# Second-layernorm variance of the untouched-node bulk rows moved from the vector engine to the scalar engine, with a centred bias row and derived means

A Trainium2 kernel in raw Bass, reviewed for correctness before it was run.

## The reference

~~~python
import numpy as np
import jax
import jax.numpy as jnp
def _softmax(x, axis=-1):
    return jax.nn.softmax(x, axis=axis)
def _gelu(x):
    return jax.nn.gelu(x, approximate=True)
def _silu(x):
    return jax.nn.silu(x)
def _sigmoid(x):
    return jax.nn.sigmoid(x)
def _layernorm(x, axis=-1, eps=1e-05):
    m = jnp.mean(x, axis=axis, keepdims=True)
    v = jnp.var(x, axis=axis, keepdims=True)
    return (x - m) / jnp.sqrt(v + eps)
def _scatter_add(tgt, idx, src, axis=0):
    return tgt.at[idx].add(src)
def _segment_sum(src, seg, n):
    return jax.ops.segment_sum(src, seg, n)
kernel_name = 'mk_gnn_resnorm_d2_gnn_r64_2f5480'
def setup_inputs(seed: int=0):
    np.random.seed(seed)
    _w = jnp.asarray
    def _rec_inputs():
        import jax
        import jax.numpy as jnp
        _gk = jax.random.key(seed)
        x = -0.0008691 + 1 * jax.random.normal(jax.random.fold_in(_gk, 1), (50000, 128), jnp.float32)
        src = jax.random.randint(jax.random.fold_in(_gk, 2), (12500,), 0, 50000, jnp.int32)
        dst = jax.random.randint(jax.random.fold_in(_gk, 3), (12500,), 0, 50000, jnp.int32)
        _o = jnp.argsort(dst, stable=True)
        src = src[_o]
        dst = dst[_o]
        edge_attr_128 = -8.513e-05 + 0.999844 * jax.random.normal(jax.random.fold_in(_gk, 12), (12500, 128), jnp.float32)
        edge_type_8 = jax.random.randint(jax.random.fold_in(_gk, 14), (12500,), 0, 8, jnp.int32)
        return (x, src, dst, edge_attr_128, edge_type_8)
    x, src, dst, edge_attr_128, edge_type_8 = _rec_inputs()
    def _L0_gnn_setup():
        import jax, jax.numpy as jnp
        import numpy as np
        N_NODES = 10000
        N_EDGES = 10000
        D = 128
        key = jax.random.key(seed)
        ks = jax.random.split(key, 10)
        sc = 1.0 / np.sqrt(D)
        return {'node_features': jax.random.normal(ks[0], (N_NODES, D), jnp.float32), 'edge_features': jax.random.normal(ks[1], (N_EDGES, D), jnp.float32), 'src': jax.random.randint(ks[2], (N_EDGES,), 0, N_NODES), 'dst': jax.random.randint(ks[3], (N_EDGES,), 0, N_NODES), 'W_node': jax.random.normal(ks[4], (D, D), jnp.float32) * sc, 'b_node': jnp.zeros((D,), jnp.float32), 'W_edge': jax.random.normal(ks[5], (D, D), jnp.float32) * sc, 'b_edge': jnp.zeros((D,), jnp.float32), 'W_msg': jax.random.normal(ks[6], (D, D), jnp.float32) * sc, 'b_msg': jnp.zeros((D,), jnp.float32)}
    _L0_gnn_all = _L0_gnn_setup()
    _L0_gnn_in = {k: v for k, v in _L0_gnn_all.items() if k in ('W_node', 'b_node', 'W_edge', 'b_edge', 'W_msg', 'b_msg')}
    del _L0_gnn_all
    def _L1_gnn_setup():
        import jax, jax.numpy as jnp
        import numpy as np
        N_NODES = 50000
        N_EDGES = 500000
        F_DIM = 128
        N_REL = 8
        N_LAYERS = 2
        NEG_SLOPE = 0.2
        def _segment_softmax(logits, seg, num_segments):
            m = jax.ops.segment_max(logits, seg, num_segments=num_segments)
            m = jax.lax.stop_gradient(m)
            e = jnp.exp(logits - m[seg])
            denom = jax.ops.segment_sum(e, seg, num_segments=num_segments)
            return e / (denom[seg] + 1e-16)
        def _rgat_layer(h, src, dst, edge_type, W, q, k, b):
            n = h.shape[0]
            xw = jnp.einsum('nf,rfg->rng', h, W)
            out_j = xw[edge_type, src]
            out_i = xw[edge_type, dst]
            logits = jax.nn.leaky_relu((out_i @ q + out_j @ k)[:, 0], NEG_SLOPE)
            alpha = _segment_softmax(logits, dst, n)
            agg = jax.ops.segment_sum(alpha[:, None] * out_j, dst, num_segments=n)
            return agg + b
        key = jax.random.key(seed)
        ks = jax.random.split(key, 6)
        x = jax.random.normal(ks[0], (N_NODES, F_DIM), dtype=jnp.float32)
        edge_index = jax.random.randint(ks[1], (2, N_EDGES), 0, N_NODES)
        edge_type = jax.random.randint(ks[2], (N_EDGES,), 0, N_REL)
        W = jax.random.normal(ks[3], (N_LAYERS, N_REL, F_DIM, F_DIM), dtype=jnp.float32) * (1.0 / np.sqrt(F_DIM)).astype(np.float32)
        att_q = jax.random.normal(ks[4], (N_LAYERS, F_DIM, 1), dtype=jnp.float32) * 0.1
        att_k = jax.random.normal(ks[5], (N_LAYERS, F_DIM, 1), dtype=jnp.float32) * 0.1
        bias = jnp.zeros((N_LAYERS, F_DIM), dtype=jnp.float32)
        return {'x': x, 'W': W, 'att_q': att_q, 'att_k': att_k, 'bias': bias, 'edge_index': edge_index, 'edge_type': edge_type}
    _L1_gnn_all = _L1_gnn_setup()
    _L1_gnn_in = {k: v for k, v in _L1_gnn_all.items() if k in ('W', 'att_q', 'att_k', 'bias')}
    del _L1_gnn_all
    return {'x': x, 'src': src, 'dst': dst, 'edge_attr_128': edge_attr_128, 'edge_type_8': edge_type_8, 'L0_gnn_W_node': _L0_gnn_in['W_node'], 'L0_gnn_b_node': _L0_gnn_in['b_node'], 'L0_gnn_W_edge': _L0_gnn_in['W_edge'], 'L0_gnn_b_edge': _L0_gnn_in['b_edge'], 'L0_gnn_W_msg': _L0_gnn_in['W_msg'], 'L0_gnn_b_msg': _L0_gnn_in['b_msg'], 'L1_gnn_W': _L1_gnn_in['W'], 'L1_gnn_att_q': _L1_gnn_in['att_q'], 'L1_gnn_att_k': _L1_gnn_in['att_k'], 'L1_gnn_bias': _L1_gnn_in['bias']}
def reference(x, src, dst, edge_attr_128, edge_type_8, L0_gnn_W_node, L0_gnn_b_node, L0_gnn_W_edge, L0_gnn_b_edge, L0_gnn_W_msg, L0_gnn_b_msg, L1_gnn_W, L1_gnn_att_q, L1_gnn_att_k, L1_gnn_bias):
    import jax
    import jax.numpy as jnp
    def _L0_gnn_ref(node_features, edge_features, src, dst, W_node, b_node, W_edge, b_edge, W_msg, b_msg):
        import jax, jax.numpy as jnp
        import numpy as np
        N_NODES = 10000
        N_EDGES = 10000
        D = 128
        h = node_features @ W_node.T + b_node
        e = edge_features @ W_edge.T + b_edge
        msg = h[src] + e
        msg = msg @ W_msg.T + b_msg
        n = node_features.shape[0]
        s = jax.ops.segment_sum(msg, dst, num_segments=n)
        deg = jax.ops.segment_sum(jnp.ones(dst.shape, msg.dtype), dst, num_segments=n)
        return s / jnp.maximum(deg, 1.0)[:, None]
    def _L1_gnn_ref(x, W, att_q, att_k, bias, edge_index, edge_type):
        import jax, jax.numpy as jnp
        import numpy as np
        N_NODES = 50000
        N_EDGES = 500000
        F_DIM = 128
        N_REL = 8
        N_LAYERS = 2
        NEG_SLOPE = 0.2
        def _segment_softmax(logits, seg, num_segments):
            m = jax.ops.segment_max(logits, seg, num_segments=num_segments)
            m = jax.lax.stop_gradient(m)
            e = jnp.exp(logits - m[seg])
            denom = jax.ops.segment_sum(e, seg, num_segments=num_segments)
            return e / (denom[seg] + 1e-16)
        def _rgat_layer(h, src, dst, edge_type, W, q, k, b):
            n = h.shape[0]
            xw = jnp.einsum('nf,rfg->rng', h, W)
            out_j = xw[edge_type, src]
            out_i = xw[edge_type, dst]
            logits = jax.nn.leaky_relu((out_i @ q + out_j @ k)[:, 0], NEG_SLOPE)
            alpha = _segment_softmax(logits, dst, n)
            agg = jax.ops.segment_sum(alpha[:, None] * out_j, dst, num_segments=n)
            return agg + b
        src, dst = (edge_index[0], edge_index[1])
        h = x
        for l in range(W.shape[0]):
            h = _rgat_layer(h, src, dst, edge_type, W[l], att_q[l], att_k[l], bias[l])
            h = jax.nn.relu(h)
        return h
    edge_index = jnp.stack([src, dst])
    x = _layernorm(x + _L0_gnn_ref(x, edge_attr_128, src, dst, L0_gnn_W_node, L0_gnn_b_node, L0_gnn_W_edge, L0_gnn_b_edge, L0_gnn_W_msg, L0_gnn_b_msg), axis=-1)
    x = _layernorm(x + _L1_gnn_ref(x, L1_gnn_W, L1_gnn_att_q, L1_gnn_att_k, L1_gnn_bias, edge_index, edge_type_8), axis=-1)
    return x
_drawn_inputs = setup_inputs
def setup_inputs(seed=0):
    import zlib
    import numpy as np
    out = dict(_drawn_inputs(seed))
    spreads = {'L0_gnn_b_node': (0.0, 0.293),
     'L0_gnn_b_edge': (0.0, 0.289),
     'L0_gnn_b_msg': (0.0, 0.268),
     'L1_gnn_bias': (0.0, 0.1)}
    factors = {'L1_gnn_att_q': 51.166, 'L1_gnn_att_k': 45.233}
    for name, (base, spread) in spreads.items():
        noise = np.random.default_rng([zlib.crc32(name.encode()), seed]).standard_normal(out[name].shape)
        drawn = base * np.exp(spread * noise) if base else spread * noise
        out[name] = jnp.asarray(drawn.astype(out[name].dtype))
    for name, factor in factors.items():
        out[name] = (out[name] * factor).astype(out[name].dtype)
    return out
~~~

## The kernel before

This version passed the check below.

Parts that the change does not touch are left out, as marked.

~~~python
from contextlib import ExitStack
import concourse.bass as bass
from concourse import mybir
ALU = mybir.AluOpType
ACT = mybir.ActivationFunctionType
AX = mybir.AxisListType
F32 = mybir.dt.float32
BF16 = mybir.dt.bfloat16
I32 = mybir.dt.int32
U8 = mybir.dt.uint8
P = 128
EPS = 1e-5
SLOPE = 0.2
BIG = 1.0e30
SKIP = 1.0e6
G = 7
class Tally:
    def __init__(self, eng, sem):
        self.eng, self.sem, self.n = eng, sem, 0
    def of(self, ins):
        ins.then_inc(self.sem, 1)
        self.n += 1
        return ins
    def wait(self, n=None):
        self.eng.wait_ge(self.sem, self.n if n is None else n)
    def step(self, ins):
        self.of(ins)
        self.wait()
def graph_layers(nc, x, src, dst, ea, typ, w_node, b_node, w_edge, b_edge, w_msg, b_msg, w_rel, att_q,
                 att_k, bias, out):
    N, D = x.shape
    E = src.shape[0]
    R = w_rel.shape[1]
    TL = -(-E // P)
    NG = TL // G
    EP = P * TL
    QF, LAST = E // P, E % P
    GD = G * D
    HALVES = ((0, 512), (512, GD))
    SL = TL
    SC = SL // 2
    assert SL == 2 * SC
    FULL, REST = E // SL, E % SL
    assert D == P and TL % G == 0 and NG % 2 == 0 and QF == TL - 1 and 0 < LAST < P
    assert FULL == P - 1 and 0 < REST < SL
    BR = 10
    BC = N // P // BR
    BREM = N - BC * BR * P
    assert BREM <= P and (N // P) % BR == 0
    SLOTS = 3
    K_A = 3
    K_H = [K_A + NG, K_A + NG + 1 + 13]
    K_M = [K_H[0] + 1, K_H[1] + 2]
    K_E = [K_H[1], BC + 1]
    END = NG * (R - 1)
    TURN = [0] + [5 * g - 1 - max(0, g - NG + 3) for g in range(1, NG)]
    HA = 8
    N0 = (TURN[HA - 1] + 4, TURN[NG - 1] + 4)
    PIECES = 8
    STORE = [n + 2 * (PIECES - 1) for n in N0]
    SUMS = [STORE[0] + 5 + 4 * g for g in range(HA)]
    for g in range(HA, NG):
        SUMS.append(max(SUMS[-1] + 4, STORE[1] + 5, (g + 1) * (R - 1) + (4 if g < NG - 1 else 2)))
    SPARE = HA - 1
    SPREAD = [max(STORE[g >= HA], (g + 1) * (R - 1)) for g in range(NG - 1)]
    SPREAD.append(max(STORE[1], SUMS[SPARE]) + 1)
    REFILLS = [g for g in range(NG) if g != SPARE] + [SPARE]
    SLOTS_ALL = SUMS[-1] + 10
    CARRIES = ("keys", "turn", "turn", "max", None, "sum", "whole", None)
    GS = G + G % 2
    W = 2 * BR + 2 * GS
    XD, XS = 2 * BR, 2 * BR + GS
    assert BR % 2 == 0
    assert 0 < K_E[1] - K_M[1] < NG and SUMS[HA] > STORE[1] + 2
    x1_table = nc.dram_tensor("x1_table", (EP, D), F32).ap()
    h1_table = nc.dram_tensor("h1_table", (EP, D), F32).ap()
    typ_rows = nc.dram_tensor("typ_rows", (TL, P), U8).ap()
    same_rows = nc.dram_tensor("same_rows", (TL, P), U8).ap()
    alpha_rows = nc.dram_tensor("alpha_rows", (TL, P), F32).ap()
    with ExitStack() as ctx:
        def sb(name, shape, dt=F32):
            return ctx.enter_context(nc.sbuf_tensor(name, shape, dt))
        def sem(name):
            return ctx.enter_context(nc.semaphore(name))
# ... lines 85 to 98 left out
        carryB = sb("carryB", [TL, TL])
        relu_row = sb("relu_row", [P, 2, P])
        turn = sb("turn", [P, P + 1])
        far = sb("far", [1, TL])
# ... lines 103 to 105 left out
        bcol = sb("bcol", [P, 8])
        first = sb("first", [P, 2])
        tail = sb("tail", [P, 1])
        skip = sb("skip", [P, 1])
        keep = sb("keep", [TL, 2])
        epsc = sb("epsc", [P, 1])
        srcI = sb("srcI", [P, TL], I32)
        dstG = sb("dstG", [P, TL], I32)
        outI = sb("outI", [P, TL], I32)
        posI = sb("posI", [P, TL], I32)
        src1 = sb("src1", [P, TL])
        rcpC = sb("rcpC", [P, TL])
        same, nxt, pre, suf, gate, rcp, qR, t0, keyed = (sb("r_" + n, [TL, P]) for n in
                                                          ("same", "next", "pre", "suf", "gate", "rcp", "q", "t0", "keyed"))
        lg_a, fm_a, mx_a = (sb("r_" + n, [P, P]) for n in ("lg", "fm", "m"))
        colbf = sb("colbf", [P, 2, 2, SC + 1], BF16)
        st = sb("st", [P, 2, W, 3])
        sd = sb("sd", [P, 2, W])
        rs = sb("rs", [P, 2, W])
        nm = sb("nm", [P, 2, W])
        ps_y = ctx.enter_context(nc.psum_tensor("ps_y", [P, 2, 1024], F32))
        ps_t = ctx.enter_context(nc.psum_tensor("ps_t", [P, 1024], F32))
        ps_k = ctx.enter_context(nc.psum_tensor("ps_k", [P, 512], F32))
        ps_s = ctx.enter_context(nc.psum_tensor("ps_s", [P, 512], F32))
        ident = identS[:, 1:P + 1]
        m_node, m_edge = mixed[:, 0, :], mixed[:, 1, :]
        hot = mixed[0:TL].rearrange("p a b -> p (a b)").bitcast(U8).rearrange("p (r e) -> p r e", e=P)
        lg, fm, mx = (a[0:TL, :] for a in (lg_a, fm_a, mx_a))
        lgC, fmC, mxC = (a[:, 0:TL] for a in (lg_a, fm_a, mx_a))
        k8c = opT[:, 1, 0:TL * R].rearrange("p (t r) -> p t r", r=R)
        kcol = opT[:, 1, TL * R:TL * R + TL]
        S0 = 6 * G
        def scr(n, width=1):
            return xd[:, S0 + n:S0 + n + width, :].rearrange("p a b -> p (a b)")
        srcR, typR, dstR, prevR, nextR = (scr(n)[0:TL, :].bitcast(I32) for n in range(5))
        dstS, aboveS, diffS, lowS = (scr(5 + n)[:, 0:SL].bitcast(I32) for n in range(4))
        srcF, dstF, outF = (scr(9 + n)[0:TL, :] for n in range(3))
        w_sm = scr(12, 3).rearrange("p (a b) -> p a b", a=3)
        w_mT = scr(15)
# ... lines 145 to 152 left out
        hits = wr[:, 0:4, :].rearrange("p a b -> p (a b)").bitcast(BF16)[:, 0:G * SC].rearrange("p (t c) -> p t c", c=SC)
        def slot(c):
            b = c % SLOTS
            return stage[:, b * BR * D:(b + 1) * BR * D].rearrange("p (r d) -> p r d", d=D)
# ... lines 157 to 162 left out
        def masked(n):
            return work[:, n % 3, :] if n % 3 < 2 else opT[:, 0, :]
        def alpha_home(g):
            return cols_of(xs, SPARE if g == NG - 1 else g)
        def back(t):
            return ps_s[:, t * P:(t + 1) * P] if t < 4 else ps_k[:, (t - 4) * P:(t - 3) * P]
        def wide(ap, n):
            return ap.unsqueeze(2).to_broadcast([ap.shape[0], ap.shape[1], n])
        def mid(ap, n):
            return ap.unsqueeze(1).to_broadcast([ap.shape[0], n, ap.shape[1]])
        src_in = sem("src_in"); idx_in = sem("idx_in"); par_in = sem("par_in"); w0_in = sem("w0_in"); w1_in = sem("w1_in")
        ea_in = [sem(f"ea_in{c}") for c in range(NG // 2)]
        flags_out = sem("flags_out"); srcB_in = sem("srcB_in")
        typB_in = [sem(f"typB_in{u}") for u in range(2)]
        sameB_in = [sem(f"sameB_in{u}") for u in range(2)]
        bulk_in = [sem(f"bulk_in{b}") for b in range(SLOTS)]
        bulk_out = [sem(f"bulk_out{b}") for b in range(SLOTS)]
        xs_in = [[sem(f"xs_in{j}{u}") for u in range(2)] for j in range(3)]
        xd_in = [sem(f"xd_in{u}") for u in range(2)]
        tab_out = [[sem(f"tab_out{j}{u}") for u in range(2)] for j in range(2)]
        rows_out = sem("rows_out")
        skips = sem("skips"); consts = sem("consts"); fills = sem("fills")
        src_f = sem("src_f"); src_T = sem("src_T"); src_r = sem("src_r"); flags_f = sem("flags_f")
        dst_f = sem("dst_f"); dst_T = sem("dst_T"); dst_r = sem("dst_r")
        diag_r = sem("diag_r"); diag_p = sem("diag_p"); deg_r = sem("deg_r"); deg_T = sem("deg_T")
        wmT_p = sem("wmT_p"); wmT_s = sem("wmT_s"); wrT_p = sem("wrT_p"); wrT_s = sem("wrT_s")
        bsum_r = sem("bsum_r"); mix_p = sem("mix_p"); mix_s = sem("mix_s"); c_r = sem("c_r")
        wqk_p = sem("wqk_p"); wqk_s = sem("wqk_s"); prol_d = sem("prol_d")
        pro = sem("dve_steps")
        b_sum = sem("b_sum"); b_sd = sem("b_sd"); b_rs = sem("b_rs"); b_norm = sem("b_norm")
        p_step = sem("p_step"); p_row = sem("p_row"); p_ready = sem("p_ready")
        a_T = sem("a_T"); a_Ts = sem("a_Ts"); a_msg = sem("a_msg"); a_ys = sem("a_ys"); a_scan = sem("a_scan")
        a_norm = sem("a_norm")
        x_T = sem("x_T"); x_used = sem("x_used")
        f_sum = sem("f_sum"); f_sd = sem("f_sd"); f_rs = sem("f_rs")
        f_rows = [sem(f"f_rows{j}") for j in range(3)]
        f_q = [sem(f"f_q{j}") for j in range(2)]; f_qs = [sem(f"f_qs{j}") for j in range(2)]
        q_T = sem("q_T"); q_used = sem("q_used")
        cy_in = sem("cy_in"); cy_ps = sem("cy_ps")
        w_diff = sem("w_diff")
        m_T = [sem(f"m_T{j}") for j in range(2)]; m_Ts = [sem(f"m_Ts{j}") for j in range(2)]
        m_mask = [sem(f"m_mask{j}") for j in range(2)]; m_used = [sem(f"m_used{j}") for j in range(2)]
        m_ys = [sem(f"m_ys{j}") for j in range(2)]
        k_s = [sem(f"k_s{j}") for j in range(2)]; k_c = [sem(f"k_c{j}") for j in range(2)]
        s_arg = [sem(f"s_arg{j}") for j in range(2)]; s_exp = [sem(f"s_exp{j}") for j in range(2)]
        s_alpha = [sem(f"s_alpha{j}") for j in range(2)]
        al_out = sem("al_out"); al_in = [sem(f"al_in{g}") for g in range(NG)]
        g_mul = [sem(f"g_mul{j}") for j in range(2)]
        g_scan = [sem(f"g_scan{j}") for j in range(2)]; g_act = [sem(f"g_act{j}") for j in range(2)]
# ... lines 212 to 222 left out
        BLOCKS = ((0, Q16), (Q16, QF))
        WHOLE = ((0, 112), (112, FULL))
        N_IDX = 4 + 3 + 3 + 3 + 3 + 2
        N_PAR = 15
        block = ctx.enter_context(nc.Block())
        @block.sync
        def _(sp):
            def load_rows(dest, v, s):
                for lo, hi in BLOCKS:
                    sp.dma_start(dest[lo:hi, :], v[lo * P:hi * P].rearrange("(t p) -> t p", p=P)).then_inc(s, 16)
                sp.dma_start(dest[QF:TL, 0:LAST], v[QF * P:E].unsqueeze(0)).then_inc(s, 16)
            def src_spread(g):
# ... lines 235 to 246 left out
            def edges(c):
                t0_, t1_ = 2 * c * G, min(2 * (c + 1) * G, QF)
                sp.dma_start(ys[:, t0_:t1_, :], ea[t0_ * P:t1_ * P].rearrange("(t p) d -> p t d", p=P)).then_inc(ea_in[c], 16)
                if t1_ == QF:
                    sp.dma_start(ys[0:LAST, QF, :], ea[QF * P:E]).then_inc(ea_in[c], 16)
                    sp.dma_start(ys[LAST:P, QF, :], ea[0:P - LAST]).then_inc(ea_in[c], 16)
            def bulk_step(k):
                b = (k - 1) % SLOTS
                sp.wait_ge(b_norm, k)
                sp.dma_start(o_bulk[:, (k - 1) * BR:k * BR, :], slot(b)).then_inc(bulk_out[b], 16)
                if k + SLOTS - 1 > BC:
                    return
                sp.wait_ge(bulk_out[b], 16 * ((k - 1) // SLOTS + 1))
                if k + SLOTS - 1 == BC:
                    sp.dma_start(slot(b)[0:BREM, 0, :], x[BC * BR * P:N]).then_inc(bulk_in[b], 16)
                    return
                c = k + SLOTS - 1
                sp.dma_start(slot(b), x_bulk[:, c * BR:(c + 1) * BR, :]).then_inc(bulk_in[b], 16)
            load_rows(srcR, src, src_in)
            sp.dma_start(srcR[QF:TL, LAST:P], src[0:P - LAST].unsqueeze(0)).then_inc(src_in, 16)
# ... lines 267 to 272 left out
            for lo, hi in BLOCKS:
                sp.dma_start(nextR[lo:hi, :], dst[lo * P + 1:hi * P + 1].rearrange("(t p) -> t p", p=P)).then_inc(idx_in, 16)
            sp.dma_start(nextR[QF:TL, 0:LAST - 1], dst[QF * P + 1:E].unsqueeze(0)).then_inc(idx_in, 16)
            for lo, hi in WHOLE:
                sp.dma_start(dstS[lo:hi, :], dst[lo * SL:hi * SL].rearrange("(p t) -> p t", t=SL)).then_inc(idx_in, 16)
            sp.dma_start(dstS[FULL:P, 0:REST], dst[FULL * SL:E].unsqueeze(0)).then_inc(idx_in, 16)
            for lo, hi in WHOLE:
                sp.dma_start(aboveS[lo + 1:hi + 1, :], dst[lo * SL:hi * SL].rearrange("(p t) -> p t", t=SL)).then_inc(idx_in, 16)
            load_rows(typR, typ, idx_in)
            sp.dma_start(typR[QF:TL, LAST:P], typ[0:P - LAST].unsqueeze(0)).then_inc(idx_in, 16)
            edges(0)
            for c in range(2):
                sp.dma_start(slot(c), x_bulk[:, c * BR:(c + 1) * BR, :]).then_inc(bulk_in[c], 16)
            sp.wait_ge(flags_f, 1)
            sp.dma_start(typ_rows, typ8).then_inc(flags_out, 16)
# ... lines 288 to 293 left out
            for c in range(2, SLOTS):
                sp.dma_start(slot(c), x_bulk[:, c * BR:(c + 1) * BR, :]).then_inc(bulk_in[c], 16)
            for k in range(1, K_A):
                bulk_step(k)
# ... lines 298 to 339 left out
            for j in range(2):
                for k in range(K_H[j], K_M[j]):
                    bulk_step(k)
                for n in range(SLOTS_ALL):
# ... lines 344 to 355 left out
                    if g < NG and r == R - 1:
# ... lines 357 to 360 left out
                        if j == 1 and K_M[j] + g == K_E[j]:
                            sp.wait_ge(b_norm, BC + 1)
                            sp.dma_start(out[BC * BR * P:N], slot(BC)[0:BREM, 0, :]).then_inc(bulk_out[BC % SLOTS], 16)
                    if j == 0 and n == END:
                        sp.wait_ge(m_used[0], END)
                        sp.dma_start(wr[:], w_rel[1].rearrange("r f g -> f r g")).then_inc(w1_in, 16)
        @block.gpsimd
        def _(pool):
# ... lines 369 to 381 left out
            nc.gpsimd.affine_select(out=identS[:], in_=identS[:], compare_op=ALU.not_equal, fill=1.0, base=1,
                                    pattern=[[-1, P + 2]], channel_multiplier=1).then_inc(consts, 1)
            def gather(g, buf, table, idx, sems, bound=None, first=None):
                u = g % 2
                if g >= 2:
# ... lines 387 to 443 left out
            for j in range(2):
# ... lines 445 to 447 left out
                for g in range(NG):
                    pool.wait_ge((a_norm, refill)[j], g + 1 if j == 0 else REFILLS.index(g) + 1)
                    gather(g, xs, (x1_table, h1_table)[j], posI, xs_in[j + 1], EP - 1)
            for b in range(SLOTS):
                pool.wait_ge(bulk_out[b], 16 * len(range(b, BC + 1, SLOTS)))
            for g in range(NG):
                pool.wait_ge(f_rows[2], g + 1)
                for t in range(g * G, g * G + G):
                    if g == NG - 1:
                        pool.wait_ge(f_rows[2], t - g * G + NG)
                    nc.gpsimd.indirect_dma_start(
                        out=out, out_offset=bass.IndirectOffsetOnAxis(ap=outI[:, t:t + 1], axis=0),
                        in_=xd[:, t, :], in_offset=None, bounds_check=N - 1, oob_is_err=False).then_inc(rows_out, 16)
            pool.wait_ge(rows_out, 16 * TL)
        @block.tensor
        def _(pe):
# ... lines 464 to 470 left out
            pe.wait_ge(diag_r, 1)
            pe.matmul(ps_k[0:TL, P:P + 2 * TL], ones[0:TL, 0:TL], diags, start=True, stop=True).then_inc(diag_p, 1)
            pe.wait_ge(par_in, 16 * N_PAR)
            pe.transpose(ps_t[:, 0:P], w_sm[:, 0, :], ident).then_inc(wmT_p, 1)
# ... lines 475 to 480 left out
            pe.wait_ge(bsum_r, 1)
            pe.matmul(ps_t[:, 3 * P:3 * P + 1], w_mT, bcol[:, 2:3], start=True, stop=True).then_inc(mix_p, 1)
            uses = [0]
            def carry_product(mat, rhs, n):
                uses[0] += 1
                pe.wait_ge(cy_in, uses[0])
                pe.matmul(ps_s[0:TL, 0:n], mat[:], rhs, start=True, stop=True).then_inc(cy_ps, 1)
            def carry_turn():
                uses[0] += 1
# ... lines 490 to 522 left out
            def messages(g):
                if g % 2 == 0:
                    pe.wait_ge(ea_in[g // 2], 16 if g < NG - 2 else 48)
                turn_group(ys, g)
                pe.wait_ge(a_Ts, turned[0])
# ... lines 528 to 536 left out
            def rows_scores(g):
                pe.wait_ge(f_rows[0], g + 1)
                turn_group(xd, g)
                pe.wait_ge(x_used, min(g + 2, NG))
                query_scores(0, g, a_Ts, turned[0])
            pe.wait_ge(wrT_s, 1)
# ... lines 543 to 574 left out
            def layer(j):
# ... lines 576 to 631 left out
                for n in range(SLOTS_ALL):
# ... lines 633 to 653 left out
                    if n == STORE[1] + 1:
                        uses[0] += 1
                        pe.wait_ge(cy_in, uses[0])
                        pe.matmul(ps_s[:, 0:1], ident[0:TL, HA * G - 1:HA * G].to_broadcast([TL, P]), keep[:, 1:2],
                                  start=True, stop=True).then_inc(cy_ps, 1)
            for j in range(2):
                layer(j)
        @block.scalar
        def _(act):
# ... lines 663 to 674 left out
            for j in range(2):
                act.dma_start(bcol[:, 5 + j:6 + j], bias[j].unsqueeze(1)).then_inc(par_in, 16)
                act.dma_start(relu_row[:, j, :], bias[j:j + 1, :].to_broadcast([P, D])).then_inc(par_in, 16)
                act.dma_start(qk[:, j, 0:1], att_q[j]).then_inc(par_in, 16)
                act.dma_start(qk[:, j, 1:2], att_k[j]).then_inc(par_in, 16)
            act.dma_start(w_all, w_rel.rearrange("l r f g -> f (l r) g")).then_inc(par_in, 16)
            act.wait_ge(wmT_p, 1)
            copy(w_mT, ps_t[:, 0:P]).then_inc(wmT_s, 1)
            act.wait_ge(wrT_p, 1)
            copy(wT[:, 0:R, :], ps_y[:, 0, :].rearrange("p (a b) -> p a b", b=P))
            copy(wT[:, R:2 * R, :], ps_y[:, 1, :].rearrange("p (a b) -> p a b", b=P)).then_inc(wrT_s, 1)
            act.wait_ge(mix_p, 1)
            copy(m_node, ps_t[:, P:2 * P]).then_inc(mix_s, 1)
            copy(m_edge, ps_t[:, 2 * P:3 * P]).then_inc(mix_s, 1)
            def root(k, lo, hi):
                h = k % 2
                return a.activation(sd[:, h, lo:hi], st[:, h, lo:hi, 2], ACT.Sqrt, bias=epsc[:, 0:1], scale=1.0 / D)
            def bulk_norm(k, rows=range(BR)):
                h = k % 2
                for r in rows:
                    n = BR + r
                    ins = a.activation(slot(k - 1)[:, r, :], slot(k - 1)[:, r, :], ACT.Identity,
                                       bias=nm[:, h, n:n + 1], scale=rs[:, h, n:n + 1])
                if rows[-1] == BR - 1:
                    ins.then_inc(b_norm, 1)
            def bulk_step(k, first=True):
                act.wait_ge(b_sum, k + 1)
                root(k, 0 if first else BR, 2 * BR).then_inc(b_sd, 1)
                act.wait_ge(b_rs, k + 1)
                bulk_norm(k)
            def norm_rows(buf, g, h, o, done, each=False):
                for t in range(G):
                    ins = a.activation(buf[:, g * G + t, :], buf[:, g * G + t, :], ACT.Identity,
                                       bias=nm[:, h, o + t:o + t + 1], scale=rs[:, h, o + t:o + t + 1])
                    if each or t == G - 1:
                        ins.then_inc(done, 1)
            def query_scores_out(j, g):
                out_of_psum(grp(q8c, g), ps_k[:, 3 * P:3 * P + G * R].rearrange("p (t r) -> p t r", r=R), f_q[j], g + 1, f_qs[j])
            turned = [0]
            def turned_out(o):
                turned[0] += 1
                out_of_psum(o, ps_t[:, 0:GD], a_T, turned[0], a_Ts)
            def messages_out(g):
                act.wait_ge(a_msg, g + 1)
                a.activation(cols_of(ys, g), ps_y[:, 0, 0:GD], ACT.Identity, bias=bcol[:, 4:5]).then_inc(a_ys, 1)
            act.wait_ge(wqk_p, 1)
            copy(wqk[:], ps_k[:, 0:4 * R].rearrange("p (a c) -> p c a", c=2)).then_inc(wqk_s, 1)
            act.wait_ge(c_r, 1)
            turned_out(opT[:, 0, :])
            act.wait_ge(b_sum, 1)
            root(0, 0, BR).then_inc(b_sd, 1)
            turned_out(opT[:, 1, :])
            messages_out(0)
            for k in range(1, K_A):
                bulk_step(k)
            for g in range(NG + 1):
                k = K_A + g - 1
# ... lines 732 to 737 left out
                if g:
                    act.wait_ge(b_rs, k + 1)
                if g == NG:
                    norm_rows(xd, g - 1, h, XD, f_rows[0])
# ... lines 742 to 749 left out
                if g:
                    turned_out(cols_of(ys, g - 1))
                    bulk_norm(k, range(BR // 2, BR))
                    norm_rows(xs, g - 1, h, XS, a_norm)
                if g < NG:
                    act.wait_ge(b_sum, k + 2)
                    root(k + 1, 0, W).then_inc(b_sd, 1)
            query_scores_out(0, NG - 1)
            for j in range(2):
# ... lines 759 to 762 left out
                def products_out(g):
                    out_of_psum(cols_of(ys, g), ps_y[:, g % 2, 0:GD], m_used[j], (g + 1) * (R - 1), m_ys[j])
                for k in range(K_H[j], K_M[j] - 1):
                    bulk_step(k)
                def relu_sums(g):
                    act.wait_ge(g_scan[j], g + 1)
                    a.activation(cols_of(ys, g), cols_of(ys, g), ACT.Relu, bias=bcol[:, 5 + j:6 + j]).then_inc(g_act[j], 1)
                def fill(g):
                    copy(grp(xs, g), mid(relu_row[:, 0, :], G)).then_inc(refill, 1)
                def h1_out(g):
                    act.wait_ge(g_T[0], g + 1)
                    copy(cols_of(ys, g), ps_t[:, 0:GD]).then_inc(f_rows[1], 1)
                    copy(grp(q8c, g), ps_t[:, GD:GD + G * R].rearrange("p (t r) -> p t r", r=R)).then_inc(f_qs[1], 1)
                def last_norm(g):
                    act.wait_ge(f_sum, g + 1)
                    root(g, XD, XD + G).then_inc(f_sd, 1)
                    act.wait_ge(f_rs, g + 1)
                    norm_rows(xd, g, g % 2, XD, f_rows[2], each=g == NG - 1)
                k = K_M[j] - 1
                act.wait_ge(b_sum, k + 1)
                root(k, 0, 2 * BR).then_inc(b_sd, 1)
                act.wait_ge(b_rs, k + 1)
                bulk_norm(k)
                rows_T(0)
                for n in range(SLOTS_ALL):
                    g, r = n // (R - 1), n % (R - 1) + 1
                    k = K_M[j] + g
                    if k < K_E[j] and r == 4:
                        act.wait_ge(b_sum, k + 1)
                        root(k, 0, 2 * BR).then_inc(b_sd, 1)
                    if k < K_E[j] and r in (6, 7):
                        if r == 6:
                            act.wait_ge(b_rs, k + 1)
                        bulk_norm(k, range((r - 6) * BR // 2, (r - 5) * BR // 2))
                    for s in range(NG):
                        if TURN[s] + 2 == n:
                            keys_out(s)
                        if s and TURN[s] == n:
                            rows_T(s)
                        if SUMS[s] == n:
                            relu_sums(s)
                        if j == 0 and SUMS[s] + 3 == n:
                            h1_out(s)
                            if s not in (SPARE, NG - 1):
                                fill(s)
                        if j == 1 and SUMS[s] + 6 == n:
                            last_norm(s)
                    for half in range(2):
                        if n == N0[half] + 8:
                            act.wait_ge(s_arg[j], half + 1)
                            ins = a.activation(lg, lg, ACT.Exp)
                            if half:
                                ins = a.activation(keep[:, 0:1], keep[:, 0:1], ACT.Exp)
                            ins.then_inc(s_exp[j], 1)
                    if j == 1 and r == R - 1 and k == K_E[j]:
                        bulk_step(BC + 1, first=False)
                    if n < END and r == R - 1:
                        products_out(g)
                if j == 0:
# ... lines 822 to 825 left out
        def _(dve):
            v = nc.vector
            T = Tally(dve, pro)
            STT, TT, TS = v.scalar_tensor_tensor, v.tensor_tensor, v.tensor_scalar
# ... lines 830 to 863 left out
            T.step(TS(diags[:, TL:2 * TL], ident[0:TL, 0:TL], suf[:, 0:1], None, ALU.mult))
            dve.sem_inc(diag_r, 1)
            def spread_steps(g):
                dve.wait_ge(srcB_in, 16 * (g + 1 if g < NG - 1 else g + 2))
                T.of(TS(stepT[:, 0, :], srcB, first[:, 0:1], None, ALU.is_ge))
                T.wait()
                TS(stepT[:, 1, :], srcB, first[:, 1:2], None, ALU.is_ge).then_inc(p_step, 1)
            spread_steps(0)
            T.of(TS(gate[:], same[:], 1.0, BIG, ALU.subtract, ALU.mult))
            T.of(scan(t0[:], same[:], ones[0:TL, :], 0.0, ALU.mult, ALU.add))
            dve.wait_ge(diag_p, 1)
            T.of(v.memset(spread[:, 0:1], 0.0))
            T.of(v.memset(spread[:, 2 * TL + 1:2 * TL + 2], 0.0))
            T.of(v.tensor_copy(spread[:, 1:2 * TL + 1], ps_k[0:TL, P:P + 2 * TL]))
            T.step(TS(far[0:1, :], ps_k[0:1, P:P + TL], 1.0, BIG, ALU.subtract, ALU.mult))
            T.of(scan(carryF[:], spread[:, 0:TL], identS[0:TL, 0:TL], 0.0, ALU.mult, ALU.add))
            T.step(scan(carryB[:, ::-1], spread[:, TL + 2:2 * TL + 2][:, ::-1], identS[0:TL, 2:TL + 2][:, ::-1],
                        0.0, ALU.mult, ALU.add))
            uses = [0]
            def hand_over():
                uses[0] += 1
                dve.sem_inc(cy_in, 1)
            def take():
                dve.wait_ge(cy_ps, uses[0])
            def carried():
                hand_over()
                take()
            dve.wait_ge(par_in, 16 * N_PAR)
            T.of(TT(bcol[:, 2:3], bcol[:, 0:1], bcol[:, 1:2], ALU.add))
            T.step(TS(relu_row[:], relu_row[:], 0.0, None, ALU.max))
            dve.sem_inc(bsum_r, 1)
            carried()
            T.step(STT(t0[:], pre[:], ps_s[0:TL, 0:1], t0[:], ALU.mult, ALU.add))
            T.step(v.reciprocal(rcp[:], t0[:]))
            dve.sem_inc(deg_r, 1)
            dve.wait_ge(mix_s, 2)
            T.step(TT(bcol[:, 4:5], ps_t[:, 3 * P:3 * P + 1], bcol[:, 3:4], ALU.add))
            dve.sem_inc(c_r, 1)
            dve.wait_ge(deg_T, 1)
            T.of(v.tensor_copy(rcpC[:], ps_s[:, 3 * P:3 * P + TL]))
            T.step(v.tensor_copy(rcp[:], typR))
            dve.sem_inc(prol_d, 1)
            def scales(k, lo, hi):
                T.step(v.reciprocal(rs[:, k % 2, lo:hi], sd[:, k % 2, lo:hi]))
                lo = max(lo, BR)
                return STT(nm[:, k % 2, lo:hi], st[:, k % 2, lo:hi, 1], -1.0, rs[:, k % 2, lo:hi], ALU.mult, ALU.mult)
            def pair_stats(h, o, rows):
                both = rows.rearrange("p a d -> p d a")
                return v.bn_stats(st[:, h, o:o + 2, :].rearrange("p a c -> p (a c)"), both)
            def single_stats(h, o, row):
                twice = row.unsqueeze(2).to_broadcast([P, D, 2])
                return v.bn_stats(st[:, h, o:o + 2, :].rearrange("p a c -> p (a c)"), twice)
            def bulk_first(k, pairs=range(BR // 2)):
                dve.wait_ge(bulk_in[k % SLOTS], 16 * (k // SLOTS + 1))
                for r in pairs:
                    T.of(pair_stats(k % 2, 2 * r, slot(k)[:, 2 * r:2 * r + 2, :]))
            def bulk_shift(k):
                for r in range(BR):
                    row = slot(k - 1)[:, r, :]
                    T.of(STT(row, row, rs[:, (k - 1) % 2, r:r + 1], relu_row[:, 1, :], ALU.mult, ALU.add))
            def bulk_second(k, pairs=range(BR // 2)):
                for r in pairs:
                    if r == 0:
                        T.wait()
                    T.of(pair_stats(k % 2, BR + 2 * r, slot(k - 1)[:, 2 * r:2 * r + 2, :]))
            def bulk_sums():
                T.wait()
                dve.sem_inc(b_sum, 1)
            def bulk_scales(k, lo=0, hi=2 * BR):
                dve.wait_ge(b_sd, k + 1)
                scales(k, lo, hi).then_inc(b_rs, 1)
            def bulk_step(k, first=True):
                if first:
                    bulk_first(k)
                bulk_shift(k)
                bulk_second(k)
                bulk_sums()
                bulk_scales(k, 0 if first else BR)
            def bulk_piece(n, k):
                if 0 < n < 3:
                    bulk_first(k, range((n - 1) * 3, min(n * 3, BR // 2)))
                elif n == 3:
                    bulk_shift(k)
                elif n == 4:
                    bulk_second(k)
                    bulk_sums()
                elif n == 6:
                    bulk_scales(k)
            def row_stats(buf, g, h, o):
                for t in range(0, G - 1, 2):
                    T.of(pair_stats(h, o + t, buf[:, g * G + t:g * G + t + 2, :]))
                if G % 2:
                    T.of(single_stats(h, o + G - 1, buf[:, g * G + G - 1, :]))
            def search(g, between):
                dve.wait_ge(p_row, g + 1)
                rows = ps_y[:, 1, :].rearrange("p (t c) -> p t c", c=P)[:, 0:G, :]
                mine = wide(grpc(src1, g), SC)
                T.of(TS(grpc(mxC, g), rows[:, :, SC], float(SC), None, ALU.mult))
                for n, (op, o, red) in enumerate(((ALU.is_le, fmC, ALU.add), (ALU.is_equal, lgC, ALU.max))):
                    T.of(TT(hits, rows[:, :, 0:SC], mine, op))
                    found = T.n
                    between(2 * n)
                    T.wait(found)
                    T.of(v.tensor_reduce(grpc(o, g), hits, AX.X, red))
                    found = T.n
                    between(2 * n + 1)
                    T.wait(found)
            def running_sums(g, n, done):
                dve.wait_ge(sameB_in[n % 2], 16 * (n // 2 + 1))
                ins = scan(cols_of(ys, g), sameB[:, n % 2, :], cols_of(ys, g), tail[:, 0:1] if g else 0.0, ALU.mult, ALU.add)
                if g < NG - 1:
                    T.step(ins)
                    ins = v.tensor_copy(tail[:], ys[:, g * G + G - 1, P - 1:P])
                ins.then_inc(done, 1)
            bulk_first(0)
            bulk_sums()
            dve.wait_ge(b_sd, 1)
            T.step(v.reciprocal(rs[:, 0, 0:BR], sd[:, 0, 0:BR]))
            dve.sem_inc(b_rs, 1)
            for k in range(1, K_A):
                bulk_step(k)
            for g in range(NG):
# ... lines 986 to 994 left out
                for t in range(G):
                    c = g * G + t
                    T.of(STT(xd[:, c, :], back(t), rcpC[:, c:c + 1], xd[:, c, :], ALU.mult, ALU.add))
                T.wait()
                dve.sem_inc(x_used, 1)
                row_stats(xd, g, h, XD)
# ... lines 1001 to 1004 left out
                else:
# ... lines 1006 to 1009 left out
                    dve.sem_inc(p_ready, 1)
                dve.wait_ge(b_sd, k + 1)
                scales(k, 0, W).then_inc(b_rs, 1)
            for r in range(R):
                T.of(TS(hot[:, r, :], rcp[:], float(r), None, ALU.is_equal))
# ... lines 1015 to 1017 left out
            for j in range(2):
# ... lines 1019 to 1026 left out
                for r in range(R):
                    T.of(scan(q8r[:, r, ::-1], nxt[:, ::-1], q8r[:, r, ::-1], 0.0, ALU.mult, ALU.add))
                T.wait()
                hand_over()
                for k in range(K_H[j] + 1, K_M[j]):
                    bulk_step(k)
                def own_queries():
                    take()
                    for r in range(R):
                        T.of(STT(q8r[:, r, :], suf[:], ps_s[0:TL, r:r + 1], q8r[:, r, :], ALU.mult, ALU.add))
                    T.wait()
                    T.step(TT(q8r[:], q8r[:], hot[:], ALU.mult))
                    T.step(v.tensor_reduce(qR[:], q8r[:].rearrange("p r e -> p e r"), AX.X, ALU.add))
                def chain(p, half):
                    if p == 0:
                        lo, hi = (HA, NG) if half else (0, HA)
                        own = slice(lo * G, hi * G)
                        if not half:
                            T.of(v.memset(kcol[:, HA * G:TL], 0.0))
                        dve.wait_ge(k_c[j], hi)
                        T.step(TT(k8c[:, own, :], k8c[:, own, :], hotE[:, own, :], ALU.mult))
                        T.step(v.tensor_reduce(kcol[:, own], k8c[:, own, :], AX.X, ALU.add))
# ... lines 1049 to 1107 left out
                def weighted(g):
# ... lines 1109 to 1112 left out
                    dve.wait_ge(al_in[g], 16 * (j + 1))
                    TT(cols_of(ys, g), alpha_home(g), cols_of(ys, g), ALU.mult).then_inc(g_mul[j], 1)
                    dve.wait_ge(g_mul[j], g + 1)
                    running_sums(g, (1 + j) * NG + g, g_scan[j])
                def last_rows(g):
# ... lines 1118 to 1120 left out
                    row_stats(xd, g, g % 2, XD)
                    T.wait()
                    dve.sem_inc(f_sum, 1)
                def last_scales(g):
                    dve.wait_ge(f_sd, g + 1)
                    scales(g, XD, XD + G).then_inc(f_rs, 1)
                for n in range(SLOTS_ALL):
                    g, r = n // (R - 1), n % (R - 1) + 1
# ... lines 1129 to 1157 left out
_INS = ['x', 'src', 'dst', 'edge_attr_128', 'edge_type_8', 'L0_gnn_W_node', 'L0_gnn_b_node', 'L0_gnn_W_edge',
        'L0_gnn_b_edge', 'L0_gnn_W_msg', 'L0_gnn_b_msg', 'L1_gnn_W', 'L1_gnn_att_q', 'L1_gnn_att_k', 'L1_gnn_bias']
def kernel(**inputs):
# ... lines 1161 to 1165 left out
    for name in _INS:
        a = np.ascontiguousarray(inputs[name])
        arrays[f"in_{name}"] = a
        args.append(nc.dram_tensor(f"in_{name}", a.shape, mybir.dt.from_np(a.dtype), kind="ExternalInput").ap())
    args.append(nc.dram_tensor("out_0", inputs["x"].shape, F32, kind="ExternalOutput").ap())
# ... lines 1171 to 1174 left out
~~~

## The change

Nodes without incoming edges go through a bulk path of two layernorms with `relu(bias[1])` added between them. From step `K_H[0]` on, the change stops running `bn_stats` on the shifted rows. `relu_row[:, 1, :]` is centred once, so a shifted row's mean is the known `m * rs`. The scalar engine sums the squared deviations with `ACT.Square` and `accum_out`, and the vector engine forms the second bias as a product of the first bias and the second scale. This takes five `bn_stats` per step off the busy vector engine and uses scalar-engine time in slots 2 and 3 of each group.

~~~diff
--- before.py
+++ after.py
@@ -122,8 +122,10 @@
         st = sb("st", [P, 2, W, 3])
         sd = sb("sd", [P, 2, W])
         rs = sb("rs", [P, 2, W])
         nm = sb("nm", [P, 2, W])
+        b_mean = sb("b_mean", [P, 1])
+        junk = sb("junk", [P, D])
         ps_y = ctx.enter_context(nc.psum_tensor("ps_y", [P, 2, 1024], F32))
         ps_t = ctx.enter_context(nc.psum_tensor("ps_t", [P, 1024], F32))
         ps_k = ctx.enter_context(nc.psum_tensor("ps_k", [P, 512], F32))
         ps_s = ctx.enter_context(nc.psum_tensor("ps_s", [P, 512], F32))
@@ -189,8 +191,9 @@
         bsum_r = sem("bsum_r"); mix_p = sem("mix_p"); mix_s = sem("mix_s"); c_r = sem("c_r")
         wqk_p = sem("wqk_p"); wqk_s = sem("wqk_s"); prol_d = sem("prol_d")
         pro = sem("dve_steps")
         b_sum = sem("b_sum"); b_sd = sem("b_sd"); b_rs = sem("b_rs"); b_norm = sem("b_norm")
+        b_shift = sem("b_shift"); b_sq = sem("b_sq")
         p_step = sem("p_step"); p_row = sem("p_row"); p_ready = sem("p_ready")
         a_T = sem("a_T"); a_Ts = sem("a_Ts"); a_msg = sem("a_msg"); a_ys = sem("a_ys"); a_scan = sem("a_scan")
         a_norm = sem("a_norm")
         x_T = sem("x_T"); x_used = sem("x_used")
@@ -696,11 +699,25 @@
                     ins = a.activation(slot(k - 1)[:, r, :], slot(k - 1)[:, r, :], ACT.Identity,
                                        bias=nm[:, h, n:n + 1], scale=rs[:, h, n:n + 1])
                 if rows[-1] == BR - 1:
                     ins.then_inc(b_norm, 1)
+            def bulk_squares(k, rows=range(BR)):
+                if rows[0] == 0:
+                    act.wait_ge(b_shift, k - K_H[0] + 1)
+                for r in rows:
+                    ins = a.activation(junk[:], slot(k - 1)[:, r, :], ACT.Square, bias=nm[:, (k - 1) % 2, r:r + 1],
+                                       accum_out=st[:, k % 2, BR + r, 2:3])
+                if rows[-1] == BR - 1:
+                    ins.then_inc(b_sq, 1)
+            def bulk_root(k, first=True):
+                act.wait_ge(b_sum, k + 1)
+                if k >= K_H[0]:
+                    act.wait_ge(b_sq, k - K_H[0] + 1)
+                root(k, 0 if first else BR, 2 * BR).then_inc(b_sd, 1)
             def bulk_step(k, first=True):
-                act.wait_ge(b_sum, k + 1)
-                root(k, 0 if first else BR, 2 * BR).then_inc(b_sd, 1)
+                if k >= K_H[0]:
+                    bulk_squares(k)
+                bulk_root(k, first)
                 act.wait_ge(b_rs, k + 1)
                 bulk_norm(k)
             def norm_rows(buf, g, h, o, done, each=False):
                 for t in range(G):
@@ -777,20 +794,17 @@
                     act.wait_ge(f_sum, g + 1)
                     root(g, XD, XD + G).then_inc(f_sd, 1)
                     act.wait_ge(f_rs, g + 1)
                     norm_rows(xd, g, g % 2, XD, f_rows[2], each=g == NG - 1)
-                k = K_M[j] - 1
-                act.wait_ge(b_sum, k + 1)
-                root(k, 0, 2 * BR).then_inc(b_sd, 1)
-                act.wait_ge(b_rs, k + 1)
-                bulk_norm(k)
+                bulk_step(K_M[j] - 1)
                 rows_T(0)
                 for n in range(SLOTS_ALL):
                     g, r = n // (R - 1), n % (R - 1) + 1
                     k = K_M[j] + g
+                    if k < K_E[j] and r in (2, 3):
+                        bulk_squares(k, range((r - 2) * BR // 2, (r - 1) * BR // 2))
                     if k < K_E[j] and r == 4:
-                        act.wait_ge(b_sum, k + 1)
-                        root(k, 0, 2 * BR).then_inc(b_sd, 1)
+                        bulk_root(k)
                     if k < K_E[j] and r in (6, 7):
                         if r == 6:
                             act.wait_ge(b_rs, k + 1)
                         bulk_norm(k, range((r - 6) * BR // 2, (r - 5) * BR // 2))
@@ -890,8 +904,11 @@
                 take()
             dve.wait_ge(par_in, 16 * N_PAR)
             T.of(TT(bcol[:, 2:3], bcol[:, 0:1], bcol[:, 1:2], ALU.add))
             T.step(TS(relu_row[:], relu_row[:], 0.0, None, ALU.max))
+            T.step(v.tensor_reduce(b_mean[:], relu_row[:, 1, :], AX.X, ALU.add))
+            T.step(TS(b_mean[:], b_mean[:], 1.0 / D, None, ALU.mult))
+            T.step(TS(relu_row[:, 1, :], relu_row[:, 1, :], b_mean[:, 0:1], None, ALU.subtract))
             dve.sem_inc(bsum_r, 1)
             carried()
             T.step(STT(t0[:], pre[:], ps_s[0:TL, 0:1], t0[:], ALU.mult, ALU.add))
             T.step(v.reciprocal(rcp[:], t0[:]))
@@ -904,9 +921,12 @@
             T.step(v.tensor_copy(rcp[:], typR))
             dve.sem_inc(prol_d, 1)
             def scales(k, lo, hi):
                 T.step(v.reciprocal(rs[:, k % 2, lo:hi], sd[:, k % 2, lo:hi]))
-                lo = max(lo, BR)
+                if K_H[0] <= k and lo < XD:
+                    if lo < BR:
+                        T.of(STT(nm[:, k % 2, lo:BR], st[:, k % 2, lo:BR, 1], -1.0, rs[:, k % 2, lo:BR], ALU.mult, ALU.mult))
+                    return TT(nm[:, k % 2, BR:hi], nm[:, (k - 1) % 2, 0:BR], rs[:, k % 2, BR:hi], ALU.mult)
                 return STT(nm[:, k % 2, lo:hi], st[:, k % 2, lo:hi, 1], -1.0, rs[:, k % 2, lo:hi], ALU.mult, ALU.mult)
             def pair_stats(h, o, rows):
                 both = rows.rearrange("p a d -> p d a")
                 return v.bn_stats(st[:, h, o:o + 2, :].rearrange("p a c -> p (a c)"), both)
@@ -932,21 +952,29 @@
             def bulk_scales(k, lo=0, hi=2 * BR):
                 dve.wait_ge(b_sd, k + 1)
                 scales(k, lo, hi).then_inc(b_rs, 1)
             def bulk_step(k, first=True):
+                if k >= K_H[0]:
+                    bulk_shift(k)
+                    T.wait()
+                    dve.sem_inc(b_shift, 1)
                 if first:
                     bulk_first(k)
-                bulk_shift(k)
-                bulk_second(k)
+                if k < K_H[0]:
+                    bulk_shift(k)
+                    bulk_second(k)
                 bulk_sums()
                 bulk_scales(k, 0 if first else BR)
             def bulk_piece(n, k):
-                if 0 < n < 3:
-                    bulk_first(k, range((n - 1) * 3, min(n * 3, BR // 2)))
+                if n == 1:
+                    bulk_shift(k)
+                elif n == 2:
+                    T.wait()
+                    dve.sem_inc(b_shift, 1)
+                    bulk_first(k, range(0, 2))
                 elif n == 3:
-                    bulk_shift(k)
+                    bulk_first(k, range(2, BR // 2))
                 elif n == 4:
-                    bulk_second(k)
                     bulk_sums()
                 elif n == 6:
                     bulk_scales(k)
             def row_stats(buf, g, h, o):
~~~

## The check

The check is the build for the chip, then a run in the instruction-level simulator with its race detector on. The run must end, and the outputs must be finite and agree with the reference within bounds. The ways it can end:

A. it passes
B. a data race: two accesses to the same memory (SBUF, PSUM or DRAM) that nothing orders, a PSUM bank conflict among them
C. a semaphore race: a wait that different increments can meet, or an increment or clear that is not ordered with a wait and can change what the wait sees
D. deadlock or hang: instructions wait on each other for ever, whether the build finds the cycle, the simulator stops, or the run times out
E. NaN or inf turns up in an output or on the way
F. wrong values: finite, but they differ from the reference by more than the check allows
G. a read of memory that was never written or still holds another tile's data, or an access out of bounds
H. the build refuses the kernel: no space, an operand or instruction that the hardware rules do not allow, or a check of the builder such as low-precision accumulation
I. the chip stops the program with an error

## The review, before the run

Constants: TL=98, NG=14, BC=39, K_H=[17,31], K_M=[18,33], K_E=[31,40], XD=20, W=36.

**Algebra.** After the shift a row is `x*rs1 + c`, where `c` has zero mean, so its mean is `m*rs1`. `nm[..., 0:BR]` holds `-m*rs1`. `Square` with that bias therefore sums to D·var. This is the unit that `root` expects, since it applies `scale=1.0 / D` to `st[..., 2]`. The new `TT` gives `-m*rs1*rs2`, the right second bias. Steps below 17 still use `bn_stats`, and centring `c` leaves that layernorm unchanged. `fill` reads `relu_row[:, 0, :]`, which is not centred.

**First new step, k=17.** It needs `nm[:, 0, 0:BR]` from `scales(16, 0, W)`. That call takes the old branch, and removing `lo = max(lo, BR)` makes it write columns 0..35. ACT has waited `b_rs` for 17 at `g == NG`. The DVE `TT` of step 17 rereads those columns. It is ordered through `b_rs`, then ACT's `root(17)`, then `b_sd` 18.

**Later steps.** `STT(nm[:, k % 2, lo:BR])` is tallied with `T.of`. The `T.wait()` before `dve.sem_inc(b_shift, 1)` covers both it and the ten shift instructions. ACT reads `nm` and `slot(k - 1)` only after `b_shift`.

**Counts.** On ACT the squares run for k=17, 18..30, 31, 32, 33..39 and 40, which is 24 steps. Waits are `k - 16`, so 1..24. `b_sq` rises once per step, on row 9. The halves `range(0,5)` and `range(5,10)` wait and increment once. The DVE gives the same 24 if its omitted calls use `bulk_step(K_H[j])`, pieces numbered by `r`, and `bulk_step(40, first=False)`; the visible ranges fit that.

**Buffers.**
- `st`: ACT writes element 2 of columns 10..19 while DVE `bulk_first(k)` writes columns 0..9. The bytes are disjoint. `root` waits on both `b_sum` and `b_sq`.
- `nm` reuse: `scales(k+1)` overwrites the half read by `bulk_squares(k)` only after `b_sd` from `root(k+1)`, which is later on ACT.
- `slot(k-1)`: the shift moves earlier, but `bulk_sums` of step k-1 already waited for the last stats read. `bulk_norm(k)` follows the squares on ACT and `b_rs`.
- `rs` and `sd`: the reciprocal is `T.step`ped before the `TT`.
- Tail step 40: `lo=BR`, so only the `TT` runs, with shapes 10 and 10. `nm[:, 1, 0:BR]` comes from step 39. Stale rows of that slot are finite.
- `last_scales` has k≤13 and lo=20, so it keeps the old branch.

**Deadlock.** ACT now waits on the DVE at `r == 2` instead of first at `r == 4`. The DVE reaches piece 2 needing nothing visible that ACT makes in the same or a later slot. `rows_T(g)` is at TURN[g], well before slot 7g. Keys for the first half finish at slot 36 and are used at 38. Exp runs at slots 46 and 74, both r=5. Sums start at 57. In the second layer the loop's squares end at slot 44, with step 40's at slot 55.

**Doubtful places.**
1. `junk` is written by ten successive Squares with no wait. Nothing reads it, and ACT is strict FIFO, as the Trainium skill's "TensorE: Matmul & The Clock Gate" states. Existing ACT code such as `bulk_norm` already relies on in-order completion by signalling only its last row. A detector that demands a wait even for same-engine write-after-write would object.
2. Space: `junk` and `b_mean` add 516 bytes per partition. `xs`, `xd`, `ys` and `stage` alone take about 166 KB, and much scratch is aliased. The skill's "SBUF — State Buffer" puts usable space at about 208 KiB. Some declarations are omitted, so the margin cannot be closed.
3. If the omitted message phase called `bulk_piece`, its missing `bulk_second` would break steps below 17. The `pairs` argument of `bulk_second` suggests that phase calls the parts directly.

The two new semaphores are monotone, each with one incrementing engine. The bias centring is fully stepped before `bsum_r`.

Least trust: the shared `junk` output, then the space.

A 63%, B 12%, C 2%, D 5%, E 1%, F 6%, G 2%, H 8%, I 1%.

Forecast: A.

## The result

The version failed with a data race.

~~~text
RaceCondition: Single-core race (core 0)
WRITE(junk) without proper synchronization with prior op WRITE(junk) which is Activation instruction #465, but this WRITE is only synchronized with Activation instructions through #451.
Prior Instruction I-5668 : ACT Activation wait:S[b_shift]>=1 out=[dt.float32@junk_set:[[128, 128], [1, 128]], dt.float32@st_set+140:[[216, 128], [1, 1]]] in=[dt.float32@stage_set+1280:[[3840, 128], [1, 128]], dt.float32@nm_set:[[72, 128], [1, 1]], 1, 0] func=ActivationFunctionType.Square 
Current Instruction I-5669 : ACT Activation out=[dt.float32@junk_set:[[128, 128], [1, 128]], dt.float32@st_set+143:[[216, 128], [1, 1]]] in=[dt.float32@stage_set+1408:[[3840, 128], [1, 128]], dt.float32@nm_set+1:[[72, 128], [1, 1]], 1, 0] func=ActivationFunctionType.Square 
~~~

## The repair

A later version passed the same check. Against the failing version:

~~~diff
--- before.py
+++ after.py
@@ -118,19 +118,19 @@
         same, nxt, pre, suf, gate, rcp, qR, t0, keyed = (sb("r_" + n, [TL, P]) for n in
                                                           ("same", "next", "pre", "suf", "gate", "rcp", "q", "t0", "keyed"))
         lg_a, fm_a, mx_a = (sb("r_" + n, [P, P]) for n in ("lg", "fm", "m"))
         colbf = sb("colbf", [P, 2, 2, SC + 1], BF16)
         st = sb("st", [P, 2, W, 3])
         sd = sb("sd", [P, 2, W])
         rs = sb("rs", [P, 2, W])
         nm = sb("nm", [P, 2, W])
         b_mean = sb("b_mean", [P, 1])
-        junk = sb("junk", [P, D])
+        junk = sb("junk", [P, BR, D], U8)
         ps_y = ctx.enter_context(nc.psum_tensor("ps_y", [P, 2, 1024], F32))
         ps_t = ctx.enter_context(nc.psum_tensor("ps_t", [P, 1024], F32))
         ps_k = ctx.enter_context(nc.psum_tensor("ps_k", [P, 512], F32))
         ps_s = ctx.enter_context(nc.psum_tensor("ps_s", [P, 512], F32))
         ident = identS[:, 1:P + 1]
         m_node, m_edge = mixed[:, 0, :], mixed[:, 1, :]
         hot = mixed[0:TL].rearrange("p a b -> p (a b)").bitcast(U8).rearrange("p (r e) -> p r e", e=P)
         lg, fm, mx = (a[0:TL, :] for a in (lg_a, fm_a, mx_a))
         lgC, fmC, mxC = (a[:, 0:TL] for a in (lg_a, fm_a, mx_a))
@@ -698,19 +698,19 @@
                     n = BR + r
                     ins = a.activation(slot(k - 1)[:, r, :], slot(k - 1)[:, r, :], ACT.Identity,
                                        bias=nm[:, h, n:n + 1], scale=rs[:, h, n:n + 1])
                 if rows[-1] == BR - 1:
                     ins.then_inc(b_norm, 1)
             def bulk_squares(k, rows=range(BR)):
                 if rows[0] == 0:
                     act.wait_ge(b_shift, k - K_H[0] + 1)
                 for r in rows:
-                    ins = a.activation(junk[:], slot(k - 1)[:, r, :], ACT.Square, bias=nm[:, (k - 1) % 2, r:r + 1],
+                    ins = a.activation(junk[:, r, :], slot(k - 1)[:, r, :], ACT.Square, bias=nm[:, (k - 1) % 2, r:r + 1],
                                        accum_out=st[:, k % 2, BR + r, 2:3])
                 if rows[-1] == BR - 1:
                     ins.then_inc(b_sq, 1)
             def bulk_root(k, first=True):
                 act.wait_ge(b_sum, k + 1)
                 if k >= K_H[0]:
                     act.wait_ge(b_sq, k - K_H[0] + 1)
                 root(k, 0 if first else BR, 2 * BR).then_inc(b_sd, 1)
             def bulk_step(k, first=True):
~~~

## Which parts matter

Each of these was run through the same check:

- only the part of the repair at lines 127 to 127 (from `junk = sb("junk", [P, D])`) of the failing version: was refused by the build ("AssertionError: activation free size mismatch: AP[0] has 1280 elements per partition, AP[1] has 128 elements per partition /   line 664, in graph_layers: @block.scalar /   line 798, in _: bulk_step(K_M[j] - 1)")
- only the part of the repair at lines 707 to 707 (from `ins = a.activation(junk[:], slot(k - 1)[:, r, :], ACT.Square, bias=nm[`) of the failing version: was refused by the build ("IndexError: too many indices for AP: access pattern is 2-dimensional, but 3 were indexed /   line 664, in graph_layers: @block.scalar /   line 798, in _: bulk_step(K_M[j] - 1)")

## Why

**The fault.** `bulk_squares` gives every row's `Square` the same full output tile:

`ins = a.activation(junk[:], slot(k - 1)[:, r, :], ACT.Square, bias=nm[:, (k - 1) % 2, r:r + 1],`

The wanted result is the sum in `accum_out=st[:, k % 2, BR + r, 2:3]`, which has its own column for each row. The elementwise output goes to the 128 elements of `junk` every time. The only wait in the function is `act.wait_ge(b_shift, k - K_H[0] + 1)`, issued once before row 0. The only increment is `b_sq`, attached to row 9. Nothing therefore tells the scalar engine that row 0's write has completed before row 1 writes the same bytes.

**The message, counted out.** `st` has 2·36·3 = 216 elements per partition, so half 1 starts at 108. Offset 140 is 108 + 10·3 + 2: half 1, column `BR + 0`, element 2. Offset 143 is column `BR + 1`. The bias operands are `nm_set` and `nm_set+1`. The input `stage_set+1280` is slot buffer 1, and 16 % 3 = 1. The wait is `S[b_shift]>=1`, so k - 17 + 1 = 1 and k = 17.

The pair is rows 0 and 1 of the first new step, `bulk_step(K_M[j] - 1)` with j = 0. Both instructions list `junk_set:[[128, 128], [1, 128]]`. The second carries no wait, and the detector counts the engine as synchronised only through #451 while the earlier write is #465. This is a write-after-write race inside one engine, on the first pair that could show it.

**The repair.** `junk` becomes `sb("junk", [P, BR, D], U8)` and the output becomes `junk[:, r, :]`. The ten rows of a step now write disjoint bytes and need no order among themselves.

The next step reuses row r's bytes. That reuse is ordered by a line already in the failing version: `act.wait_ge(b_sq, k - K_H[0] + 1)` in `bulk_root`. There the scalar engine waits on its own row 9 before it goes on.

The two hunks need each other. With only the declaration, the build refused 1280 elements against 128. With only the indexing, it refused three indices on a two-dimensional tile. Both refusals are shape errors, so neither run tells anything more about the race.

**Cure or silence.** The name `junk` is new in this change and its only use is as this output, so no instruction reads it. The repair removes the overlap rather than hiding it, but the overlapped bytes never carried a result. No value used later is read from `junk`.

The smaller dtype saves space: 10·128 bytes is 1280 per partition, against 5120 for fp32 rows. Whether fp32 rows would fit is not run. The Trainium skill's "ScalarE activation tables: per-element evaluation and per-set limits" says the accumulator adds the fp32 results. That agrees with the repaired version staying within bounds with a one-byte `junk`.

**What has nothing to do with it.** The centred `relu_row`, the product form of `nm`, the `b_shift` and `b_sq` counts and the moved shift are untouched by the repair, and the repaired version passes. A wait on the previous `Square` before each row should also order the writes, at the cost of stalls; this is not run.

## On a chip

Harm on a chip is unlikely. Nothing reads `junk`, so the order of the writes into it cannot change a result, and the sums land in separate `st` columns. This rests on the code; the strict FIFO statement that the review cites points the same way, but no chip run is shown.

## The review in hindsight

The review named the cause exactly: "`junk` is written by ten successive Squares with no wait". It listed this first among the doubtful places, gave it the least trust, and said which kind of detector would object. It still chose A and left B at 12%.

The step that went wrong is the use of this precedent: "Existing ACT code such as `bulk_norm` already relies on in-order completion by signalling only its last row." That precedent covers a different case. `bulk_norm` writes `slot(k - 1)[:, r, :]`, a different row on each trip, so the writes of one call do not overlap. Signalling on the last one shows only that a later waiter may infer the earlier completions. It does not show that an overlapping write may be issued without a wait.

The code gave the opposite precedent for overlap. The vector engine waits on its own semaphore in `dve.wait_ge(g_mul[j], g + 1)` before scanning the same columns, and `T.step` or `T.wait` stands between many dependent vector instructions in the printed code. The "strict FIFO" statement is about the chip's queue and does not settle what the detector accepts, as the review itself allowed.

The space worry can be closed now: the repaired `junk` takes 1280 bytes against 512 and still builds. The algebra, the counts and the buffer reuse were right, as far as the passing repair shows.

## What to carry to other kernels

When an instruction is added only for its accumulator, check where its unwanted elementwise output goes. A shared scratch tile makes successive instructions on one engine overlap, and here the race detector refused a write over a write that the engine had not waited for, even though nobody reads the bytes. Give each instruction in the unsynchronised run its own slice, and find the wait that orders the next reuse. When citing existing code as a precedent, check that its instructions really touch the same bytes.
